# A change to a kernel

A Trainium2 kernel in Tile. Each change is traced through the code before it is run; then its result is given, and at the end why.

## The inputs

From the reference program:

~~~python
kernel_name = 'mk_adj_ffn_d1_adj_1024_ff8b70'
def setup_inputs(seed: int = 0):
    np.random.seed(seed)
    _w = jnp.asarray
    def _rec_inputs():
        import jax
        import jax.numpy as jnp
        _gk = jax.random.key(seed)
        x = -0.0002928 + 1 * jax.random.normal(jax.random.fold_in(_gk, 1), (128, 128, 1024), jnp.float32)
        _a = jax.random.bernoulli(jax.random.fold_in(_gk, 2), 0.03125, (128, 128, 128))
        adj = _a.astype(jnp.int32)
        return x, adj
    x, adj = _rec_inputs()
    def _L0_gnn_setup():
        import jax, jax.numpy as jnp
        import numpy as np
        NEG_INF = -9000000000000000.0
        ALPHA = 0.2
        H, F = (16, 64)
        key = jax.random.key(seed)
        k1, k2, k3, k4, k5 = jax.random.split(key, 5)
        B, N, D = (8, 512, 1024)
        h = jax.random.normal(k1, (B, N, D), dtype=jnp.float32)
        adj = jax.random.randint(k2, (B, N, N), 0, 2, dtype=jnp.int32)
        adj_weight = jax.random.uniform(k3, (B, N, N), dtype=jnp.float32)
        W = jax.random.normal(k4, (1, D, D), dtype=jnp.float32) * (1.414 * (6.0 / (2 * D)) ** 0.5)
        a = jax.random.normal(k5, (1, H, 2 * F, 1), dtype=jnp.float32) * 0.1
        return {'h': h, 'adj': adj, 'adj_weight': adj_weight, 'W': W, 'a': a}
    _L0_gnn_all = _L0_gnn_setup()
    _L0_gnn_in = {k: v for k, v in _L0_gnn_all.items() if k in ('W', 'a', )}
    del _L0_gnn_all
    def _L0_ffn_setup():
        import jax, jax.numpy as jnp
        import numpy as np
        B, L, H = (32, 512, 1024)
        E, R, TOP_K = (8, 16, 2)
        def _gates(cls, router_w):
            logits = jnp.einsum('bh,eh->be', cls, router_w)
            top_vals, top_idx = jax.lax.top_k(logits, TOP_K)
            mask = jnp.full_like(logits, -jnp.inf)
            rows = jnp.arange(logits.shape[0])[:, None]
            mask = mask.at[rows, top_idx].set(top_vals)
            return jax.nn.softmax(mask, axis=1)
        key = jax.random.key(seed)
        k1, k2, k3, k4 = jax.random.split(key, 4)
        x = jax.random.normal(k1, (B, L, H), dtype=jnp.float32)
        router_w = jax.random.normal(k2, (E, H), dtype=jnp.float32) * 0.02
        lora_down = jax.random.normal(k3, (E, R, H), dtype=jnp.float32) * (1.0 / np.sqrt(H))
        lora_up = jax.random.normal(k4, (E, H, R), dtype=jnp.float32) * (1.0 / np.sqrt(R))
        return {'x': x, 'router_w': router_w, 'lora_down': lora_down, 'lora_up': lora_up}
    _L0_ffn_all = _L0_ffn_setup()
    _L0_ffn_in = {k: v for k, v in _L0_ffn_all.items() if k in ('router_w', 'lora_down', 'lora_up', )}
    del _L0_ffn_all
    return {
        "x": x,
        "adj": adj,
        "L0_gnn_W": _L0_gnn_in["W"],
        "L0_gnn_a": _L0_gnn_in["a"],
        "L0_ffn_router_w": _L0_ffn_in["router_w"],
        "L0_ffn_lora_down": _L0_ffn_in["lora_down"],
        "L0_ffn_lora_up": _L0_ffn_in["lora_up"],
    }
~~~

## The kernel

This version passes the check below. Parts that the changes do not touch are left out, as marked.

~~~python
from contextlib import ExitStack
import concourse.bass as bass
import concourse.tile as tile
from concourse import mybir
from concourse.masks import make_identity
from concourse._compat import with_exitstack
F32 = mybir.dt.float32
F32R = mybir.dt.float32r
I32 = mybir.dt.int32
U32 = mybir.dt.uint32
U16 = mybir.dt.uint16
AF = mybir.ActivationFunctionType
ALU = mybir.AluOpType
AX = mybir.AxisListType
NEG_INF = -9000000000000000.0
NO_ENTRY = -3.0e38
ALPHA = 0.2
EPS = 1e-5
TINY = 1e-30
@with_exitstack
def adj_ffn_kernel(
    ctx: ExitStack,
# ... lines 23 to 35 left out
):
    nc = tc.nc
    B, N, D = x.shape
    P = 128
    KC = D // P
    KH = KC // 2
    F = 64
    H = D // F
    ER = up_t.shape[0]
    E = router_t.shape[1]
    R = ER // E
    TOP = 2
    GR = TOP * R
    HALF = 512
    NH = D // HALF
    HPH = HALF // F
    CPH = HALF // P
    NG, _, G, _ = adj.shape
    RP = P // G
    RD = D // RP
    QC = HALF // 2
    HPQ = QC // F
    QE = QC + HPQ
    assert N == P and ER == P and E == 8 and G == 4 and G * GR == P
    const = ctx.enter_context(tc.tile_pool(name="const", bufs=1))
    work = ctx.enter_context(tc.tile_pool(name="work", bufs=2))
    small = ctx.enter_context(tc.tile_pool(name="small", bufs=3))
    ps_w = ctx.enter_context(tc.tile_pool(name="ps_w", bufs=2, space=bass.MemoryType.PSUM))
    ps_m = ctx.enter_context(tc.tile_pool(name="ps_m", bufs=4, space=bass.MemoryType.PSUM))
    ctx.enter_context(tc.manual_schedule(engines={
        mybir.EngineType.PE, mybir.EngineType.DVE, mybir.EngineType.Activation,
        mybir.EngineType.Pool, mybir.EngineType.SP}))
    X, XT, MV, RSTD, WH, SC, PARTS, PH, SUMS, ATT, TT, ACC = ({} for _ in range(12))
    GRP = {}
    dram = ctx.enter_context(tc.tile_pool(name="dram", bufs=1, space=bass.MemoryType.DRAM))
    table = dram.tile([E * P, KC * R], F32, name="table")
    router_table = dram.tile([P, E * KC], F32, name="router_table")
    B11, B21, B22, T1, T2, T3, NT4 = range(7)
    w_sb = const.tile([P, 7, KH, 2, QE], F32, name="w_sb")
    BLOCK = [[B11, B21], [T1, B22]]
    MAIN, SCORES = slice(0, QC), slice(QC, QE)
    def in_two(t):
        return t.rearrange("p (j c) -> p j c", j=2)
    def load_x(q):
        for i in (2 * q, 2 * q + 1):
            X[i] = work.tile([P, D], F32, tag="x", name="xn", bufs=10)
            nc.sync.dma_start(X[i], x[i])
    def load_xt(q):
        XT[q] = work.tile([P, 2, KC, P], F32, tag="xt", name="xt")
        for t in range(2):
            nc.sync.dma_start(XT[q][:, t], x_t[2 * q + t])
    def load_adj(g):
        adj_i = work.tile([P, G, N], I32, tag="adj_i", name="adj_i", bufs=1)
        nc.sync.dma_start(adj_i, adj[g])
        adj_f = work.tile([P, G, N], F32R, tag="adj_f", name="adj_f")
        nc.gpsimd.dma_start(adj_f, adj_t[g])
        GRP[g] = {"adj_i": adj_i, "adj_f": adj_f}
    def w_at(h, k):
        return w_sb[:, BLOCK[h][k // KH], k % KH]
    a_cols = small.tile([P, 2, KC], F32, tag="a_cols", name="a_cols", bufs=1)
    nc.scalar.dma_start(a_cols, a_t)
    xt = XT[0] = work.tile([P, 2, KC, P], F32, tag="xt", name="xt")
    nc.sync.dma_start(xt[:, 0, 0:KH], x_t[0, :, 0:KH])
    for k in range(0, KH, 2):
        nc.sync.dma_start(w_sb[:, B11, k:k + 2], w[:, 0, k:k + 2])
    nc.sync.dma_start(w_sb[:, B21], w[:, 1])
    nc.sync.dma_start(xt[:, 0, KH:KC], x_t[0, :, KH:KC])
    nc.sync.dma_start(xt[:, 1], x_t[1])
    for i, b in ((2, B22), (3, T1)):
        nc.sync.dma_start(w_sb[:, b], w[:, i])
    for i in range(2):
        X[i] = work.tile([P, D], F32, tag="x", name="xn", bufs=10)
    nc.sync.dma_start(X[0], x[0])
    wt_sb = work.tile([P, KH, D], F32, tag="y_t", name="wt_sb", bufs=1)
    wt_at = [wt_sb[:, c] for c in range(KH)]
    wt_at += [work.tile([P, D], F32, tag="x", name="wt", bufs=10) for _ in range(KH)]
# ... lines 112 to 115 left out
    first_s3 = work.tile([P, 2, KH, P], F32, tag="x", name="first_s3", bufs=10)[:, 0]
    scratch = work.tile([P, D], F32, tag="x", name="scratch", bufs=10)
    router_sb = const.tile([P, E, RD], F32, name="router_sb")
    router_k = small.tile([P, E, KC], F32, tag="router_k", name="router_k", bufs=1)
    down_sb = work.tile([P, G * TOP, R, KC], F32, tag="down", name="down_sb", bufs=1)
    def load_experts():
        nc.sync.dma_start(router_sb, router_t)
        nc.sync.dma_start(router_k, router_c)
        nc.sync.dma_start(down_sb, down_t)
    mean_of, sum_of = (work.tile([P, P], F32, tag="dn", name=n) for n in ("mean_of", "sum_of"))
    nc.vector.memset(mean_of, 1.0 / D)
    nc.vector.memset(sum_of, 1.0 / 32)
    def stay_busy(n, of):
        idle = ps_m.tile([P, P], F32, tag="pm", name="idle")
        for _ in range(n):
            nc.tensor.matmul(idle, of, of, start=True, stop=True)
    stay_busy(9, mean_of)
    ident = const.tile([P, P], F32, name="ident")
    make_identity(nc, ident)
    half_pow = const.tile([P, 1], F32, name="half_pow")
    nc.vector.memset(half_pow, -0.5)
    fold = small.tile([P, H], F32, tag="fold", name="fold", bufs=1)
    nc.vector.tensor_reduce(fold, ident.rearrange("p (t h) -> p h t", t=KH)[:, 0:H], AX.X, ALU.add)
    ones = const.tile([P, P], F32, name="ones")
    nc.vector.memset(ones, 1.0)
    of_graph = const.tile([P, G], F32, name="of_graph")
    nc.vector.tensor_reduce(of_graph, ident.rearrange("p (g r) -> p g r", g=G), AX.X, ALU.add)
    slot = const.tile([P, G * TOP], F32, name="slot")
    nc.vector.tensor_reduce(slot, ident.rearrange("p (j r) -> p j r", r=R), AX.X, ALU.add)
    order = const.tile([P, E], F32, name="order")
    for e in range(E):
        nc.vector.memset(order[:, e:e + 1], float(E - e))
    own_order = const.tile([P, 1], F32, name="own_order")
    at_slot = small.tile([P, G * TOP], F32, tag="own", name="at_slot", bufs=2)
    nc.vector.tensor_tensor(at_slot, slot, order, ALU.mult)
    nc.vector.tensor_reduce(own_order, at_slot, AX.X, ALU.add)
    a_two = work.tile([P, KC, 32], F32, tag="up", name="a_two", bufs=1)
    w_mean, ROWS = [], []
    def place_a():
        nc.vector.memset(a_two, 0.0)
        for half in range(2):
            for f in range(2):
                rows, chunks = slice(f * F, (f + 1) * F), slice(half * KH, (half + 1) * KH)
                nc.vector.tensor_tensor(a_two[rows, chunks, 2 * half + f],
                                        a_cols[rows, 0, chunks], a_cols[rows, 1, chunks], ALU.add)
    def fourths(*parts):
        sizes = [rows[0].free_size() for rows in parts]
        pc = ps_m.tile([P, HALF], F32, tag="pm", name="pc")[:, 0:sum(sizes)]
# ... lines 164 to 171 left out
        part = work.tile([P, HALF], F32, tag="hp", name="part")[:, 0:at]
        nc.scalar.copy(part, pc)
        return part
    def partial_means(h):
        return fourths([w_at(h, k)[:, :, MAIN] for k in range(KC)])
    def column_means(part):
        pc = ps_m.tile([P, HALF], F32, tag="pm", name="w_mean")
        nc.tensor.matmul(pc, sum_of, part, start=True, stop=True)
        w_mean.append(in_two(pc))
    def center_block(h, b):
        part = w_sb[:, b, :, :, MAIN]
        nc.vector.tensor_tensor(part, part, w_mean[h][:, None].to_broadcast(part.shape),
                                ALU.subtract)
    def score_rows(n, half):
        if half == 0:
            ROWS.append(ps_m.tile([P, HALF], F32, tag="pm", name="rows"))
        for t in range(KH):
            c = half * KH + t
            nc.tensor.matmul(ROWS[n][t * 32:(t + 1) * 32], a_two[:, c],
                             wt_at[c][:, n * HALF:(n + 1) * HALF],
                             start=(half == 0), stop=(half == 1), tile_position=(0, t * 32))
    def center_rows():
        rows = ROWS
        sums = small.tile([P, NH], F32, tag="sums", name="sums", bufs=1)
        for n in range(NH):
            nc.vector.tensor_reduce(sums[:, n:n + 1], rows[n], AX.X, ALU.add)
        less = small.tile([P, 1], F32, tag="less", name="less", bufs=1)
        nc.vector.tensor_tensor(less, sums[:, 0:1], sums[:, 1:2], ALU.add)
        nc.vector.tensor_scalar(less, less, -1.0 / D, None, op0=ALU.mult)
        turned = work.tile([P, NH, HALF], F32, tag="tt", name="score_rows")
        for n in range(NH):
            nc.scalar.activation(turned[:, n], rows[n], AF.Identity, bias=less)
        return turned
    def turn_rows(turned):
        for u in range(2):
            pt = ps_m.tile([P, KH, P], F32, tag="pm", name="cols")
            for k in range(KH):
                nc.tensor.transpose(pt[:, k], turned[:, u, k * P:(k + 1) * P], ident)
            for half in range(2):
                nc.scalar.copy(
                    a_two[:, u * KH:(u + 1) * KH, half * HPH:(half + 1) * HPH].rearrange(
                        "p k (t f) -> p k t f", f=2),
                    pt.rearrange("p k (t r) -> p k t r", t=KH)[:, :, :, 2 * half:2 * half + 2])
    def score_columns():
        def own(u, h):
            return a_two[:, u * KH:(u + 1) * KH, h * HPH:(h + 1) * HPH].rearrange(
                "p k (j c) -> p k j c", j=2)
        of = {b: w_sb[:, b, :, :, SCORES] for b in range(7)}
# ... lines 220 to 227 left out
    def first_scores():
        ps = ps_m.tile([P, HALF], F32, tag="pm", name="ps")[:, 0:2 * P]
        for u in range(2):
            for c in range(KH):
                k = u * KH + c
                nc.tensor.matmul(ps[c * 32:(c + 1) * 32], a_two[:, k], xt[:, :, k],
                                 start=(u == 0), stop=(u == 1), tile_position=(0, c * 32))
        part = work.tile([P, 2, P], F32, tag="hp", name="part")
        nc.scalar.copy(part, ps.rearrange("p (t n) -> p t n", t=2))
        return part
    def turn_scores(part):
        ps = ps_m.tile([P, HALF], F32, tag="pm", name="ps")
        for t in range(2):
            nc.tensor.matmul(ps[:, t * H:(t + 1) * H], part[:, t], fold, start=True, stop=True)
        SC[0] = small.tile([P, 2, H], F32, tag="sc0", name="sc0", bufs=1)
        nc.scalar.copy(SC[0], ps[:, 0:2 * H].rearrange("p (t h) -> p t h", t=2))
    def table_parts():
        return fourths([down_sb.rearrange("p e r k -> p k (e r)")[:, k] for k in range(KC)])
    def router_sums():
        sums = small.tile([P, E], F32, tag="sums", name="sums", bufs=1)
        nc.vector.tensor_reduce(sums, router_sb, AX.X, ALU.add)
        return sums
    down_row = up_row = None
    def experts(part, sums):
        nonlocal down_row, up_row
        pr = ps_m.tile([P, HALF], F32, tag="pm", name="pr")
# ... lines 254 to 258 left out
        nc.vector.scalar_tensor_tensor(
            router_k, pr[:, ER:ER + E, None].to_broadcast([P, E, KC]), -1.0 / G, router_k,
            op0=ALU.mult, op1=ALU.add)
        nc.sync.dma_start(router_table, router_k.rearrange("p e k -> p (e k)"))
        down = down_sb.rearrange("p e r k -> p (e r) k")
        nc.vector.tensor_tensor(down, down, pr[:, 0:ER, None].to_broadcast([P, ER, KC]),
                                ALU.subtract)
        nc.sync.dma_start(table.rearrange("(e p) c -> p e c", p=P),
                          down_sb.rearrange("p e r k -> p e (r k)"))
        rows = work.tile([P, P], I32, tag="hp", name="rows")
        nc.gpsimd.iota(rows, pattern=[[0, G * TOP], [1, R]], base=E * R, channel_multiplier=0)
        at_r = work.tile([P, P], F32, tag="hp", name="at_r")
        nc.vector.tensor_tensor(at_r, rows, ident, ALU.mult)
        up_row = const.tile([P, 1], F32, name="up_row")
        nc.vector.tensor_reduce(up_row, at_r, AX.X, ALU.add)
        row = small.tile([P, 1], I32, tag="row", name="row", bufs=1)
        nc.gpsimd.iota(row, pattern=[[0, 1]], base=E * P, channel_multiplier=1)
        down_row = const.tile([P, 1], F32, name="down_row")
        nc.vector.tensor_copy(down_row, row)
    def stats(i, mv):
        st = small.tile([P, NH, 6], F32, tag="stats", name="stats")
        for h in range(NH):
            nc.vector.bn_stats(st[:, h, :], X[i][:, h * HALF:(h + 1) * HALF])
        nc.vector.bn_aggr(mv[:, i % 2], st)
    def rstd_of(dst, var):
        nc.gpsimd.tensor_scalar(dst, var, EPS, None, op0=ALU.add)
        nc.gpsimd.tensor_tensor(dst, dst, half_pow.to_broadcast([P, 2]), ALU.pow)
    def first_stats(i):
        q = i // 2
        if i % 2 == 0:
            MV[q] = small.tile([P, 2, 2], F32, tag="mv", name="mv")
        stats(i, MV[q])
        if i % 2:
            RSTD[q] = small.tile([P, 2], F32, tag="rstd", name="rstd")
            rstd_of(RSTD[q], MV.pop(q)[:, :, 1])
    def sums_of(i):
        q, t = divmod(i, 2)
        if t == 0:
            MV[q] = small.tile([P, 2, 6], F32, tag="row_sums", name="row_sums", bufs=2)
        mv = MV[q][:, t]
        for h in range(NH):
            nc.scalar.activation(scratch[:, h * HALF:(h + 1) * HALF],
                                 X[i][:, h * HALF:(h + 1) * HALF], AF.Identity,
                                 accum_out=mv[:, h:h + 1])
        nc.gpsimd.tensor_tensor(mv[:, 2:3], mv[:, 0:1], mv[:, 1:2], ALU.add)
        nc.gpsimd.tensor_scalar(mv[:, 3:4], mv[:, 2:3], -1.0 / D, None, op0=ALU.mult)
    def less():
        got = small.tile([P, 3], F32, tag="less", name="less", bufs=1)
        nc.gpsimd.tensor_scalar(got, MV[0][:, 0, 0:3], -1.0, None, op0=ALU.mult)
        return got
    def squares_of(q):
        for t in range(2):
            mv = MV[q][:, t]
            nc.scalar.activation(scratch, X[2 * q + t], AF.Square, bias=mv[:, 3:4],
                                 accum_out=mv[:, 4:5])
        RSTD[q] = small.tile([P, 2], F32, tag="rstd", name="rstd")
        nc.gpsimd.tensor_scalar(RSTD[q], MV.pop(q)[:, :, 4], 1.0 / D, EPS, op0=ALU.mult,
                                op1=ALU.add)
        nc.gpsimd.tensor_tensor(RSTD[q], RSTD[q], half_pow.to_broadcast([P, 2]), ALU.pow)
    def pair_sums(q):
        xt = XT[q]
        a11, a12 = xt[:, 0, 0:KH], xt[:, 0, KH:KC]
        a21, a22 = xt[:, 1, 0:KH], xt[:, 1, KH:KC]
        s1, s2, s4 = (work.tile([P, KH, P], F32, tag=n, name=n, bufs=b)
                      for n, b in (("s1", 1), ("s2", 1), ("s4", 2)))
        nc.gpsimd.tensor_tensor(s1, a21, a22, ALU.add)
        nc.gpsimd.tensor_tensor(s2, s1, a11, ALU.subtract)
        s3 = a21 if q else first_s3
        nc.gpsimd.tensor_tensor(s3, a11, a21, ALU.subtract)
        nc.gpsimd.tensor_tensor(s4, a12, s2, ALU.subtract)
        SUMS[q] = (s1, s2, s3, s4)
    def group_adj(g):
        st = GRP[g]
        nz = work.tile([P, G, N], F32, tag="hp", name="nz")
        nc.vector.tensor_scalar(nz, st["adj_i"], 0.0, None, op0=ALU.not_equal)
        n = small.tile([P, 2, G], F32, tag="n", name="n")
        nc.vector.tensor_reduce(n[:, 0], nz, AX.X, ALU.add)
        nc.gpsimd.tensor_scalar(n[:, 1], n[:, 0], -1.0, float(N), op0=ALU.mult, op1=ALU.add)
        full = small.tile([P, G], F32, tag="full", name="full")
        nc.gpsimd.tensor_scalar(full, n[:, 1], 0.0, NO_ENTRY, op0=ALU.is_equal, op1=ALU.mult)
        neg = small.tile([P, G], F32, tag="negv", name="negv")
        nc.gpsimd.tensor_scalar(neg, full, NEG_INF, None, op0=ALU.min)
        st.update(n=n, neg=neg)
    def project(q):
        xt = XT.pop(q)
        a11, a12, a22 = xt[:, 0, 0:KH], xt[:, 0, KH:KC], xt[:, 1, KH:KC]
        s1, s2, s3, s4 = SUMS.pop(q)
        wh = WH[q] = work.tile([P, 3, 2, QE], F32, tag="wh", name="wh", bufs=1)
        if q:
            SC[q] = small.tile([P, 2, HPQ], F32, tag="sc", name="sc")
        PARTS[q] = work.tile([P, 2, 2 * NH, HALF], F32R, tag="parts", name="parts", bufs=1)
        cols = slice(0, QE) if q else MAIN
        def bank():
            return ps_w.tile([P, 2, HALF], F32, tag="pw", name="pw")
        def product(dst, first, lhs, rhs, half_way=None):
            order = [(j, k) for j in range(2) for k in range(KH)]
            if q == 0:
                order.sort(key=lambda at: at[1])
            for at, (j, k) in enumerate(order):
                if half_way and at == KH:
                    half_way()
                nc.tensor.matmul(dst[:, j, cols], lhs[:, k, :], w_sb[:, rhs, k, j, cols],
                                 start=(first and k == 0), stop=(k == KH - 1),
                                 skip_group_check=not first)
        def temp(tag):
            return work.tile([P, 2, QE], F32, tag=tag, name=tag, bufs=1)
        def read(dst, src, plus):
            nc.vector.tensor_tensor(dst[:, :, cols], src[:, :, cols], plus[:, :, cols], ALU.add)
        p1, u2, u4 = (temp(n) for n in ("p1", "u2", "u4"))
        WH["p1"] = p1
        banks = {}
        def to(name):
            if name not in banks:
                banks[name] = bank()
                return banks[name], True
            return banks[name], False
        def product_1():
            product(*to("x"), a11, B11)
            nc.scalar.copy(p1[:, :, cols], banks["x"][:, :, cols])
        def product_2():
            product(*to("x"), a12, B21, None if q else keep("", column_means, "part 0")[0])
            WH[q, 0] = banks["x"]
            if q:
                high(q, 0)
                nc.scalar.copy(SC[q], banks["x"][:, :, SCORES])
        def product_6():
            product(*to("y"), s2, T2)
            read(u2, banks["y"], p1)
        def product_5():
            product(*to("y"), s1, T1)
            read(u4, banks["y"], p1)
            if q == 0:
                read(wh[:, 2], banks["z"], u4)
        def product_7():
            product(*to("z"), s3, T3, None if q else keep("", column_means, "part 1")[0])
            if q:
                read(wh[:, 2], banks["z"], u4)
        def product_3():
            product(*to("y"), s4, B22)
            read(wh[:, 0], banks["y"], p1)
        def product_4():
            product(*to("z"), a22, NT4, None if q else keep("scores", first_scores)[0])
            read(wh[:, 1], banks["z"], u2)
        for step in ((product_1, product_6, product_2, product_5, product_7, product_3, product_4)
                     if q else
                     (product_1, product_2, product_7, product_6, product_5, product_3, product_4)):
            step()
            yield
    def of_block(q, b):
        wh = WH[q][:, b - 1] if b else WH[q, 0]
        return wh[:, :, MAIN], RSTD[q][:, b // 2:b // 2 + 1]
    def high(q, b):
        block, rstd = of_block(q, b)
        nc.scalar.mul(in_two(PARTS[q][:, 0, b]), block, rstd)
    def low(q, b):
        block, rstd = of_block(q, b)
        nc.vector.scalar_tensor_tensor(in_two(PARTS[q][:, 1, b]), block, rstd,
                                       in_two(PARTS[q][:, 0, b].bitcast(F32)),
                                       op0=ALU.mult, op1=ALU.subtract)
    def attention_weights(q):
        g, first = divmod(2 * q, G)
        st = GRP[g]
        shape = [P, 2, H]
        pair = slice(first, first + 2)
        neg = st["neg"][:, pair, None].to_broadcast(shape)
        rstd = RSTD[q]
        e = small.tile(shape, F32, tag="e", name="e", bufs=2)
        blocks = e.rearrange("p t (h j c) -> p (t h) j c", h=NH, j=2)
        sc = SC.pop(q)
        for dst, raw in (((blocks[:, 1:], WH[q][:, :, :, SCORES]), (blocks[:, 0], sc)) if q
                         else ((e, sc),)):
            nc.vector.scalar_tensor_tensor(dst, raw, ALPHA, raw, op0=ALU.mult, op1=ALU.max)
        nc.vector.tensor_mul(e, e, rstd[:, :, None].to_broadcast(shape))
        m = small.tile(shape, F32, tag="m", name="m", bufs=2)
        nc.vector.tensor_tensor(m, e, neg, ALU.max)
        p = small.tile([P, 2, 2, H], F32, tag="p", name="p", bufs=2)
# ... lines 435 to 438 left out
        z = small.tile([P, 2, 2, H], F32, tag="z", name="z", bufs=2)
        nc.vector.tensor_mul(z, p, st["n"][:, :, pair, None].to_broadcast(z.shape))
        den = small.tile(shape, F32, tag="den", name="den", bufs=2)
        nc.vector.scalar_tensor_tensor(den, z[:, 0], TINY, z[:, 1], op0=ALU.add, op1=ALU.add)
        nc.vector.reciprocal(den, den)
        ATT[q] = small.tile(shape, F32, tag="att", name="att")
        nc.vector.tensor_mul(ATT[q], p[:, 0], den)
    def attend(i):
        g, t = divmod(i, G)
        q = i // 2
        PH[i] = [ps_m.tile([P, HALF], F32, tag="pm", name="ph") for _ in range(NH)]
        for h in range(NH):
            for s in range(2):
                nc.tensor.matmul(PH[i][h], GRP[g]["adj_f"][:, t, :], PARTS[q][:, s, NH * (i % 2) + h],
                                 start=(s == 0), stop=(s == 1))
    def update(i):
        att = ATT[i // 2]
        xt = X[i]
        hp = work.tile([P, D], F32, tag="hp", name="hp")
        for h, ph in enumerate(PH.pop(i)):
            nc.vector.tensor_tensor(
                hp[:, h * HALF:(h + 1) * HALF].rearrange("p (h f) -> p h f", f=F),
                ph.rearrange("p (h f) -> p h f", f=F),
                att[:, i % 2, h * HPH:(h + 1) * HPH, None].to_broadcast([P, HPH, F]),
                ALU.mult,
            )
        ex = work.tile([P, D], F32, tag="ex", name="ex", bufs=1)
        nc.scalar.activation(ex, hp, AF.Exp)
        nc.vector.scalar_tensor_tensor(xt, hp, 0.0, xt, op0=ALU.max, op1=ALU.add)
        if i < B - 2:
            nc.vector.scalar_tensor_tensor(xt, ex, 1.0, xt, op0=ALU.min, op1=ALU.add)
        else:
            acc = ACC[i] = small.tile([P, 4], F32, tag="row_sums", name="acc", bufs=2)
            nc.vector.scalar_tensor_tensor(xt, ex, 1.0, xt, op0=ALU.min, op1=ALU.add,
                                           accum_out=acc[:, 0:1])
            nc.gpsimd.tensor_scalar(acc[:, 1:2], acc[:, 0:1], -1.0 / D, None, op0=ALU.mult)
    def second_stats(i):
        g, t = divmod(i, G)
        st = GRP[g]
        if t == 0:
            for n in ("rstd", "mul", "off"):
                st[n] = small.tile([P, G], F32, tag=n + "2", name=n + "2")
        if t % 2 == 0:
            st["mv"] = small.tile([P, 2, 2], F32, tag="mv", name="mv")
        mv = st["mv"]
        if i < B - 2:
            stats(i, mv)
        else:
            acc = ACC[i]
            nc.gpsimd.tensor_scalar(mv[:, t % 2, 0:1], acc[:, 1:2], -1.0, None, op0=ALU.mult)
            nc.gpsimd.tensor_scalar(mv[:, t % 2, 1:2], acc[:, 2:3], 1.0 / D, None, op0=ALU.mult)
        if t % 2:
            rstd, mul, off = (st[n][:, t - 1:t + 1] for n in ("rstd", "mul", "off"))
            rstd_of(rstd, mv[:, :, 1])
            if t == G - 1:
                row_devs(g)
            nc.gpsimd.tensor_scalar(mul, rstd, 1.0, None, op0=ALU.add)
            nc.gpsimd.tensor_tensor(off, mv[:, :, 0], rstd, ALU.mult)
            nc.gpsimd.tensor_scalar(off, off, -1.0, -1.0, op0=ALU.mult, op1=ALU.add)
    def squares_at_end(i):
        acc = ACC[i]
        junk = work.tile([P, D], F32, tag="tt", name="junk")
        nc.scalar.activation(junk, X[i], AF.Square, bias=acc[:, 1:2], accum_out=acc[:, 2:3])
    def y_of(i):
        g, t = divmod(i, G)
        if t == 0:
            GRP[g]["y_t"] = work.tile([P, KC, G * P], F32, tag="y_t", name="y_t", bufs=1)
        return GRP[g]["y_t"][:, :, t * P:(t + 1) * P]
    def turn(i):
        halves = work.tile([P, 2, D], U16, tag="hp", name="halves")
        nc.scalar.copy(halves, X[i].bitcast(U16).rearrange("p (d s) -> p s d", s=2))
        TT[i] = work.tile([P, 2 * KC, P], U16, tag="tt", name="tt")
        nc.sync.dma_start(TT[i], halves.rearrange("p s d -> p (s d)"), transpose=True)
    def rejoin(i):
        nc.scalar.copy(y_of(i).bitcast(U16).rearrange("p k (n s) -> p s k n", s=2),
                       TT.pop(i).rearrange("p (s k) n -> p s k n", s=2))
    def turn_at_end(i):
        TT[i] = [ps_m.tile([P, CPH, P], F32, tag="pm", name="pt") for _ in range(NH)]
        for h, pt in enumerate(TT[i]):
            for c in range(CPH):
                k = h * CPH + c
                nc.tensor.transpose(pt[:, c, :], X[i][:, k * P:(k + 1) * P], ident)
    def keep_turned(i):
        y = y_of(i)
        for h, pt in enumerate(TT.pop(i)):
            (nc.vector.tensor_copy if h and i == B - 1 else nc.scalar.copy)(
                y[:, h * CPH:(h + 1) * CPH], pt)
    def join(i):
        g, t = divmod(i, G)
        nc.scalar.activation(X[i], X[i], AF.Identity, bias=GRP[g]["off"][:, t:t + 1],
                             scale=GRP[g]["mul"][:, t:t + 1])
    def first_row(i):
        g, t = divmod(i, G)
        if t == 0:
            GRP[g]["rows"] = dram.tile([G, D], F32, tag="rows", name="rows", bufs=2)
        nc.sync.dma_start(GRP[g]["rows"][t:t + 1], X[i][0:1])
    def spread_rows(g):
        st = GRP[g]
        st["row"] = small.tile([P, RD], F32, tag="first_row", name="first_row", bufs=2)
        nc.scalar.dma_start(st["row"], st["rows"].rearrange("g (c d) -> (g c) d", d=RD))
    def row_devs(g):
        st = GRP[g]
        if g < NG - 1:
            st["add"] = small.tile([P, G * E + G], F32, tag="add", name="add", bufs=1)
        nc.gpsimd.tensor_scalar(st["add"][:, G * E:], st["rstd"], ident[:, 0:1], None,
                                op0=ALU.mult)
    def row_parts(g):
        st = GRP[g]
        prod = work.tile([P, E, RD], F32, tag="hp", name="prod")
        nc.vector.tensor_tensor(prod, router_sb, st["row"][:, None].to_broadcast([P, E, RD]),
                                ALU.mult)
        part = small.tile([P, E], F32, tag="part", name="part", bufs=1)
        nc.vector.tensor_reduce(part, prod, AX.X, ALU.add)
        nc.vector.tensor_tensor(st["add"][:, 0:G * E].rearrange("p (g e) -> p g e", g=G),
                                of_graph[:, :, None].to_broadcast([P, G, E]),
                                part[:, None].to_broadcast([P, G, E]), ALU.mult)
    def turned_parts(g, last):
        st = GRP[g]
        n = 1 if last else G - 1
        if not last:
            st["add"] = small.tile([P, G * E + G], F32, tag="add", name="add", bufs=1)
        add = st["add"][:, 0:G * E].rearrange("p (g e) -> p g e", g=G)[:, G - 1:G] if last else (
            st["add"][:, 0:(G - 1) * E].rearrange("p (g e) -> p g e", e=E))
        shape = [P, n, E, KC]
        prod = work.tile(shape, F32, tag="hp", name="prod")
        router = router_all.rearrange("p (o e k) -> p o e k", o=1, e=E)
        if last:
            pieces = [(pt.rearrange("p (o c) n -> p o n c", o=1)[:, :, 0:1],
                       slice(h * CPH, (h + 1) * CPH)) for h, pt in enumerate(TT[g * G + G - 1])]
        else:
            pieces = [(st["y_t"].rearrange("p k (g n) -> p g n k", g=G)[:, 0:n, 0:1],
                       slice(0, KC))]
        for rows, k in pieces:
            part = prod[:, :, :, k]
            nc.vector.tensor_tensor(part, rows.to_broadcast(part.shape),
                                    router[:, :, :, k].to_broadcast(part.shape), ALU.mult)
        nc.vector.tensor_reduce(add, prod, AX.X, ALU.add)
    def logits(g):
        st = GRP[g]
        st["pl"] = ps_m.tile([P, HALF], F32, tag="pm", name="pl")
        st["dev"] = st["pl"][:, G * E:G * E + G]
        if g < NG - 1:
            nc.tensor.matmul(st["pl"][:, 0:G * E + G], ones, st["add"], start=True, stop=True)
            return
        nc.tensor.matmul(st["pl"][:, 0:G * E], ones, st["add"][:, 0:G * E], start=True, stop=True)
        down_dense(g, 2, 2, range(0, 5))
        st["dev"] = ps_m.tile([P, HALF], F32, tag="pm", name="dev")[:, 0:G]
        nc.tensor.matmul(st["dev"], ones, st["add"][:, G * E:], start=True, stop=True)
        down_dense(g, 2, 2, range(5, KC))
    def choose(g):
        st = GRP[g]
        shape = [P, G, E]
        lg = small.tile(shape, F32, tag="lg", name="lg", bufs=1)
        nc.vector.tensor_copy(lg, st["pl"][:, 0:G * E].rearrange("p (g e) -> p g e", g=G))
        top = small.tile([P, TOP, G], F32, tag="top", name="top", bufs=2)
        val = small.tile([P, 2, G, TOP], F32, tag="val", name="val", bufs=2)
        mark = small.tile(shape, F32, tag="mark", name="mark", bufs=2)
        by_order = order[:, None].to_broadcast(shape)
        for s in range(TOP):
            if s:
                nc.vector.tensor_tensor(mark, by_order,
                                        val[:, 0, :, 0:1].to_broadcast(shape), ALU.is_equal)
                nc.vector.scalar_tensor_tensor(lg, mark, NO_ENTRY, lg, op0=ALU.mult, op1=ALU.add)
            nc.vector.tensor_reduce(top[:, s], lg, AX.X, ALU.max)
            nc.vector.tensor_tensor(mark, lg, top[:, s, :, None].to_broadcast(shape), ALU.is_equal)
            nc.vector.tensor_tensor(mark, mark, by_order, ALU.mult)
            nc.vector.tensor_reduce(val[:, 0, :, s], mark, AX.X, ALU.max)
        pr = small.tile([P, 2, G], F32, tag="pr", name="pr", bufs=2)
        nc.vector.tensor_tensor(pr[:, 0], top[:, 1], top[:, 0], ALU.subtract)
        nc.vector.tensor_tensor(pr[:, 0], pr[:, 0], st["dev"], ALU.mult)
        st.update(val=val, pr=pr)
    def own(val, name):
        mine = small.tile([P, G * TOP], F32, tag="own", name="own", bufs=2)
        nc.vector.tensor_tensor(mine, val.rearrange("p g s -> p (g s)"), slot, ALU.mult)
        got = small.tile([P, 1], F32, tag=name, name=name)
        nc.vector.tensor_reduce(got, mine, AX.X, ALU.add)
        return got
    def ratio(g):
        pr = GRP[g]["pr"]
        nc.scalar.activation(pr[:, 1], pr[:, 0], AF.Exp)
    def weigh(g):
        st = GRP[g]
        gate, pr = st["val"][:, 1], st["pr"]
        nc.vector.tensor_scalar(gate[:, :, 0], pr[:, 1], 1.0, None, op0=ALU.add)
        nc.vector.reciprocal(gate[:, :, 0], gate[:, :, 0])
        nc.vector.tensor_mul(gate[:, :, 1], pr[:, 1], gate[:, :, 0])
        if g < NG - 1:
            st["gate"] = own(gate, "gate")
    def fetch(g):
        st = GRP[g]
        chosen = st["val"][:, 0]
        at_down = small.tile([P, G * TOP], U32, tag="at_down", name="at_down", bufs=2)
        nc.vector.tensor_scalar(at_down, chosen.rearrange("p g s -> p (g s)"), float(-P), down_row,
                                op0=ALU.mult, op1=ALU.add)
        at_up = small.tile([P, 1], U32, tag="at_up", name="at_up", bufs=2)
        nc.vector.tensor_scalar(at_up, own(chosen, "of_slot"), float(-R), up_row, op0=ALU.mult,
                                op1=ALU.add)
        st["down"] = work.tile([P, G * TOP * R, KC], F32, tag="down", name="down", bufs=1)
# ... lines 637 to 640 left out
        st["up"] = work.tile([P, D], F32, tag="up", name="up", bufs=1)
# ... lines 642 to 644 left out
    def ffn_down(g):
        st = GRP[g]
        pd = ps_m.tile([P, HALF], F32, tag="pm", name="pd")
        for k in range(KC):
            for t in range(G):
                nc.tensor.matmul(pd[t * GR:(t + 1) * GR, 0:P],
                                 st["down"][:, t * GR:(t + 1) * GR, k],
                                 st["y_t"][:, k, t * P:(t + 1) * P],
                                 start=(k == 0), stop=(k == KC - 1),
                                 tile_position=(0, t * GR))
        st["dn"] = work.tile([P, P], F32, tag="dn", name="dn")
        nc.scalar.mul(st["dn"], pd[:, 0:P], st["gate"])
    def ffn_up(part):
        g, h = part
        st = GRP[g]
        cols = slice(h * HALF, (h + 1) * HALF)
        pu = [ps_m.tile([P, HALF], F32, tag="pm", name="pu") for _ in range(G)]
# ... lines 662 to 665 left out
        for t in range(G):
            y = X[g * G + t]
            nc.vector.scalar_tensor_tensor(y[:, cols], pu[t], st["rstd"][:, t:t + 1], y[:, cols],
                                           op0=ALU.mult, op1=ALU.add)
            if h:
                nc.sync.dma_start(out[g * G + t], X.pop(g * G + t))
    block = [w_sb[:, b].rearrange("p k j c -> p (k j c)") for b in (B11, B21)]
    up_all = block[0][:, 0:D]
# ... lines 674 to 676 left out
    def load_all():
        nc.sync.dma_start(down_of_rows.rearrange("p e r k -> p e (r k)"),
                          table.rearrange("(e p) c -> p e c", p=P))
        nc.sync.dma_start(up_all, up_t)
    def load_router():
        nc.sync.dma_start(router_all, router_table)
    def order_all():
        nc.scalar.copy(down_all, down_of_rows.rearrange("p e r k -> p k e r"))
    def down_dense(g, t, n, chunks=range(8)):
        st = GRP[g]
        if "pd" not in st:
            st["pd"] = ps_w.tile([P, 2, HALF], F32, tag="pw", name="pd_all")[:, 0]
        cols = slice(t * P, (t + n) * P)
        for k in chunks:
            nc.tensor.matmul(st["pd"][:, cols], down_all[:, k].rearrange("p e r -> p (e r)"),
                             st["y_t"][:, k, cols], start=(k == 0), stop=(k == KC - 1))
    def gates_dense(g):
        st = GRP[g]
        val = st["val"].rearrange("p v g s -> p v (g s)")
        hit = small.tile([P, G * TOP], F32, tag="own", name="hit", bufs=2)
        nc.vector.tensor_scalar(hit, val[:, 0], own_order, None, op0=ALU.is_equal)
        nc.vector.tensor_tensor(hit, hit, val[:, 1], ALU.mult)
        gate = small.tile([P, G], F32, tag="gate_all", name="gate_all", bufs=1)
        nc.vector.tensor_reduce(gate, hit.rearrange("p (g s) -> p g s", g=G), AX.X, ALU.add)
        st["dn"] = work.tile([P, G, P], F32, tag="s1", name="dn_all", bufs=1)
        pd = st["pd"].rearrange("p (t n) -> p t n", t=G)
        for t in (slice(0, 1), slice(1, G)):
            nc.vector.tensor_tensor(st["dn"][:, t], pd[:, t],
                                    gate[:, t, None].to_broadcast(pd[:, t].shape), ALU.mult)
    def up_dense(g):
        st = GRP[g]
        for t in range(G):
            y = X.pop(g * G + t)
            for h in range(NH):
                cols = slice(h * HALF, (h + 1) * HALF)
                pu = ps_m.tile([P, HALF], F32, tag="pm", name="pu")
                nc.tensor.matmul(pu, st["dn"][:, t], up_all[:, cols], start=True, stop=True)
                nc.vector.scalar_tensor_tensor(y[:, cols], pu, st["rstd"][:, t:t + 1], y[:, cols],
                                               op0=ALU.mult, op1=ALU.add)
                (nc.sync, nc.scalar)[h].dma_start(out[g * G + t, :, cols], y[:, cols])
    def combine(dst, x, y, op):
        nc.vector.tensor_tensor(w_sb[:, dst, :, :, MAIN], w_sb[:, x, :, :, MAIN],
                                w_sb[:, y, :, :, MAIN], op)
    def keep_c11():
        bank = WH[0, 0]
        WH[0, 0] = work.tile([P, 2, QC], F32, tag="hp", name="c11")
        nc.scalar.copy(WH[0, 0], bank[:, :, MAIN])
    def correct(less, halves):
        c, by = (WH[0, 0], less[:, 2:3]) if halves == 2 else (WH["p1"][:, :, MAIN], less[:, 0:1])
        nc.vector.scalar_tensor_tensor(c, w_mean[0], by, c, op0=ALU.mult, op1=ALU.add)
    got = {}
    def keep(name, f, *of):
        def task():
            got[name] = f(*(got.get(o, o) for o in of))
        return (task,)
    def prepare(gaps):
        gaps[0] += [(place_a,), (pair_sums, 0)]
# ... lines 734 to 747 left out
    NQ = B // 2
    for q in range(NQ + 2):
        gaps = [[] for _ in range(8)]
        if q == 0:
            prepare(gaps)
        g, part = divmod(q - 2, 2)
        ffn = 0 <= g < NG
        if ffn and not part:
            gaps[6] += [(logits, g), (choose, g)]
            if g < NG - 1:
                gaps[6].append((fetch, g))
        if q < NQ:
            gaps[6] += [(high, q, 3), (high, q, 1)]
            gaps[7].append((high, q, 2))
        if ffn and not part:
            gaps[6].append((ratio, g))
            if g == NG - 1:
                gaps[6].append((weigh, g))
        if 0 < q <= NQ:
            i = 2 * q - 2
            gaps[0].append((attention_weights, q - 1))
            gaps[1] += [(attend, i), (update, i)]
            gaps[2].append((attend, i + 1))
            if q < NQ:
                gaps[2].append((second_stats, i))
            if q < NQ:
                gaps[3].append((second_stats, i + 1))
                gaps[2] += [(turn, i), (update, i + 1)]
                gaps[3].insert(0, (turn, i + 1))
                gaps[4].append((rejoin, i))
                gaps[5].append((rejoin, i + 1))
            else:
                gaps[2] += [(squares_at_end, i), (update, i + 1), (turn_at_end, i),
                            (keep_turned, i)]
                gaps[3] += [(squares_at_end, i + 1), (turned_parts, NG - 1, False),
                            (turn_at_end, i + 1), (stay_busy, 1, ident), (turned_parts, NG - 1, True),
                            (keep_turned, i + 1), (second_stats, i), (second_stats, i + 1)]
            gaps[5 if q < NQ else 7] += [(join, i), (join, i + 1)]
            if i < B - G:
                gaps[1].append((first_row, i))
                gaps[2].append((first_row, i + 1))
        if q + 1 < NQ:
            if q:
                gaps[3].append((first_stats, 2 * q + 2))
            gaps[4 if q else 5].append((pair_sums, q + 1))
            if q:
                gaps[4].append((first_stats, 2 * q + 3))
        if ffn and not part:
            if g < NG - 1:
                gaps[3].append((spread_rows, g))
                gaps[4].append((row_parts, g))
        if q == NQ - 1:
            gaps[1].append((load_all,))
            gaps[3].append((load_router,))
            gaps[5].append((order_all,))
        if q == NQ:
            gaps[2].insert(1, (down_dense, NG - 1, 0, 2, range(0, 4)))
            gaps[3][0:0] = [(down_dense, NG - 1, 0, 2, range(4, 8)), (stay_busy, 2, ident)]
        if ffn and part and g == NG - 1:
            gaps[0] += [(gates_dense, g), (up_dense, g)]
        elif ffn and part:
            gaps[0].append((weigh, g))
            gaps[4].insert(0, (ffn_down, g))
            gaps[5].insert(0, (ffn_up, (g, 0)))
            gaps[6].append((ffn_up, (g, 1)))
        if q % 2 == 0 and q < NQ:
            gaps[5].append((group_adj, q // 2))
            if q // 2 + 1 < NG:
                gaps[5].append((load_adj, q // 2 + 1))
        if q < NQ:
            if q:
                gaps[3].insert(0, (low, q, 0))
            gaps[6 if q else 7] += [(low, q, 3), (low, q, 1)]
        if q + 1 < NQ:
            load_xt(q + 1)
            load_x(q + 1)
        if q == 0:
            gaps[7] += [(sums_of, 2), (sums_of, 3)]
        if q == 1:
            gaps[0].append((squares_of, 1))
            gaps[5] += [keep("tables", table_parts), keep("router", router_sums)]
            gaps[7].append(keep("", experts, "tables", "router"))
        products = project(q) if q < NQ else iter(())
        for gap in gaps:
            for f, *args in gap:
                f(*args)
            next(products, None)
def kernel(x, adj, L0_gnn_W, L0_gnn_a, L0_ffn_router_w, L0_ffn_lora_down, L0_ffn_lora_up):
# ... lines 836 to 842 left out
    E, R, D = down.shape
    B, N, _ = x.shape
    P, G = 128, 4
    W = W.reshape(D, D)
# ... lines 847 to 851 left out
    laid = {
# ... lines 853 to 861 left out
        "router_t": np.tile(router.reshape(E, P // G, -1).transpose(1, 0, 2), (G, 1, 1)),
        "up_t": up.transpose(0, 2, 1).reshape(E * R, D),
    }
    nc = bacc.Bacc("TRN2", target_bir_lowering=False, num_devices=1)
    arrays, args = {}, []
    for name, v in laid.items():
        v = np.ascontiguousarray(v)
        arrays[f"in_{name}"] = v
        args.append(nc.dram_tensor(f"in_{name}", v.shape, mybir.dt.from_np(v.dtype),
                                   kind="ExternalInput").ap())
    args.append(nc.dram_tensor("out_y", x.shape, F32, kind="ExternalOutput").ap())
    with tile.TileContext(nc) as tc:
        adj_ffn_kernel(tc, *args)
    r = run_bass_kernel_spmd(nc, [arrays], core_ids=[0])
    return r.results[0]["out_y"]
~~~

## The check

Each version is built for the chip and then run in the instruction-level simulator with its race detector on. The run must end, and the outputs must be finite and agree with the reference within bounds. A version can fail by a data race, a semaphore race, a deadlock, NaN or inf, wrong values, a read of memory that it has not written, or a refusal by the build. The simulator fills memory that was never written with NaN and refuses most reads of bytes that still belong to an earlier tile. Tile gives a tile its slot at its first write; tiles of one tag take their slots in the order in which the code first writes them, while other ready work may be reordered; a deadlock over slots is found when the kernel is built.

## Change 1, to the kernel above

~~~diff
--- before.py
+++ after.py
@@ -6,6 +6,7 @@
 from concourse._compat import with_exitstack
 F32 = mybir.dt.float32
 F32R = mybir.dt.float32r
+BF16 = mybir.dt.bfloat16
 I32 = mybir.dt.int32
 U32 = mybir.dt.uint32
 U16 = mybir.dt.uint16
@@ -360,11 +361,9 @@
                 nc.tensor.matmul(dst[:, j, cols], lhs[:, k, :], w_sb[:, rhs, k, j, cols],
                                  start=(first and k == 0), stop=(k == KH - 1),
                                  skip_group_check=not first)
-        def temp(tag):
-            return work.tile([P, 2, QE], F32, tag=tag, name=tag, bufs=1)
         def read(dst, src, plus):
             nc.vector.tensor_tensor(dst[:, :, cols], src[:, :, cols], plus[:, :, cols], ALU.add)
-        p1, u2, u4 = (temp(n) for n in ("p1", "u2", "u4"))
+        p1 = work.tile([P, 2, QE], F32, tag="p1", name="p1", bufs=1)
         WH["p1"] = p1
         banks = {}
         def to(name):
@@ -383,22 +382,22 @@
                 nc.scalar.copy(SC[q], banks["x"][:, :, SCORES])
         def product_6():
             product(*to("y"), s2, T2)
-            read(u2, banks["y"], p1)
+            read(wh[:, 1], banks["y"], p1)
         def product_5():
             product(*to("y"), s1, T1)
-            read(u4, banks["y"], p1)
+            read(wh[:, 2], banks["y"], p1)
             if q == 0:
-                read(wh[:, 2], banks["z"], u4)
+                read(wh[:, 2], banks["z"], wh[:, 2])
         def product_7():
             product(*to("z"), s3, T3, None if q else keep("", column_means, "part 1")[0])
             if q:
-                read(wh[:, 2], banks["z"], u4)
+                read(wh[:, 2], banks["z"], wh[:, 2])
         def product_3():
             product(*to("y"), s4, B22)
             read(wh[:, 0], banks["y"], p1)
         def product_4():
             product(*to("z"), a22, NT4, None if q else keep("scores", first_scores)[0])
-            read(wh[:, 1], banks["z"], u2)
+            read(wh[:, 1], banks["z"], wh[:, 1])
         for step in ((product_1, product_6, product_2, product_5, product_7, product_3, product_4)
                      if q else
                      (product_1, product_2, product_7, product_6, product_5, product_3, product_4)):
@@ -465,40 +464,33 @@
         ex = work.tile([P, D], F32, tag="ex", name="ex", bufs=1)
         nc.scalar.activation(ex, hp, AF.Exp)
         nc.vector.scalar_tensor_tensor(xt, hp, 0.0, xt, op0=ALU.max, op1=ALU.add)
-        if i < B - 2:
-            nc.vector.scalar_tensor_tensor(xt, ex, 1.0, xt, op0=ALU.min, op1=ALU.add)
-        else:
-            acc = ACC[i] = small.tile([P, 4], F32, tag="row_sums", name="acc", bufs=2)
-            nc.vector.scalar_tensor_tensor(xt, ex, 1.0, xt, op0=ALU.min, op1=ALU.add,
-                                           accum_out=acc[:, 0:1])
-            nc.gpsimd.tensor_scalar(acc[:, 1:2], acc[:, 0:1], -1.0 / D, None, op0=ALU.mult)
-    def second_stats(i):
-        g, t = divmod(i, G)
-        st = GRP[g]
+        q, t = divmod(i, 2)
         if t == 0:
+            ACC[q] = small.tile([P, 3, 2], F32, tag="acc", name="acc", bufs=2)
+        acc = ACC[q][:, :, t:t + 1]
+        nc.vector.scalar_tensor_tensor(xt, ex, 1.0, xt, op0=ALU.min, op1=ALU.add,
+                                       accum_out=acc[:, 0])
+        nc.vector.tensor_scalar(acc[:, 1], acc[:, 0], -1.0 / D, None, op0=ALU.mult)
+    def squares(i):
+        acc, t = ACC[i // 2], i % 2
+        unread = work.tile([P, D], BF16, tag="unread", name="unread", bufs=1)
+        nc.scalar.activation(unread, X[i], AF.Square, bias=acc[:, 1, t:t + 1],
+                             accum_out=acc[:, 2, t:t + 1])
+    def second_stats(q):
+        g, first = divmod(2 * q, G)
+        st = GRP[g]
+        if first == 0:
             for n in ("rstd", "mul", "off"):
                 st[n] = small.tile([P, G], F32, tag=n + "2", name=n + "2")
-        if t % 2 == 0:
-            st["mv"] = small.tile([P, 2, 2], F32, tag="mv", name="mv")
-        mv = st["mv"]
-        if i < B - 2:
-            stats(i, mv)
-        else:
-            acc = ACC[i]
-            nc.gpsimd.tensor_scalar(mv[:, t % 2, 0:1], acc[:, 1:2], -1.0, None, op0=ALU.mult)
-            nc.gpsimd.tensor_scalar(mv[:, t % 2, 1:2], acc[:, 2:3], 1.0 / D, None, op0=ALU.mult)
-        if t % 2:
-            rstd, mul, off = (st[n][:, t - 1:t + 1] for n in ("rstd", "mul", "off"))
-            rstd_of(rstd, mv[:, :, 1])
-            if t == G - 1:
-                row_devs(g)
-            nc.gpsimd.tensor_scalar(mul, rstd, 1.0, None, op0=ALU.add)
-            nc.gpsimd.tensor_tensor(off, mv[:, :, 0], rstd, ALU.mult)
-            nc.gpsimd.tensor_scalar(off, off, -1.0, -1.0, op0=ALU.mult, op1=ALU.add)
-    def squares_at_end(i):
-        acc = ACC[i]
-        junk = work.tile([P, D], F32, tag="tt", name="junk")
-        nc.scalar.activation(junk, X[i], AF.Square, bias=acc[:, 1:2], accum_out=acc[:, 2:3])
+        rstd, mul, off = (st[n][:, first:first + 2] for n in ("rstd", "mul", "off"))
+        acc = ACC.pop(q)
+        nc.gpsimd.tensor_scalar(rstd, acc[:, 2], 1.0 / D, EPS, op0=ALU.mult, op1=ALU.add)
+        nc.gpsimd.tensor_tensor(rstd, rstd, half_pow.to_broadcast([P, 2]), ALU.pow)
+        if first:
+            row_devs(g)
+        nc.gpsimd.tensor_scalar(mul, rstd, 1.0, None, op0=ALU.add)
+        nc.gpsimd.tensor_tensor(off, acc[:, 1], rstd, ALU.mult)
+        nc.gpsimd.tensor_scalar(off, off, -1.0, None, op0=ALU.add)
     def y_of(i):
         g, t = divmod(i, G)
         if t == 0:
@@ -769,19 +761,16 @@
             gaps[1] += [(attend, i), (update, i)]
             gaps[2].append((attend, i + 1))
             if q < NQ:
-                gaps[2].append((second_stats, i))
-            if q < NQ:
-                gaps[3].append((second_stats, i + 1))
-                gaps[2] += [(turn, i), (update, i + 1)]
-                gaps[3].insert(0, (turn, i + 1))
+                gaps[2] += [(turn, i), (update, i + 1), (squares, i)]
+                gaps[3] += [(turn, i + 1), (squares, i + 1), (second_stats, q - 1)]
                 gaps[4].append((rejoin, i))
                 gaps[5].append((rejoin, i + 1))
             else:
-                gaps[2] += [(squares_at_end, i), (update, i + 1), (turn_at_end, i),
+                gaps[2] += [(squares, i), (update, i + 1), (turn_at_end, i),
                             (keep_turned, i)]
-                gaps[3] += [(squares_at_end, i + 1), (turned_parts, NG - 1, False),
+                gaps[3] += [(squares, i + 1), (turned_parts, NG - 1, False),
                             (turn_at_end, i + 1), (stay_busy, 1, ident), (turned_parts, NG - 1, True),
-                            (keep_turned, i + 1), (second_stats, i), (second_stats, i + 1)]
+                            (keep_turned, i + 1), (second_stats, q - 1)]
             gaps[5 if q < NQ else 7] += [(join, i), (join, i + 1)]
             if i < B - G:
                 gaps[1].append((first_row, i))
~~~

### Trace

1. Hunks in order.
 - `BF16` is defined.
 - `project`: `temp`, `u2` and `u4` go, and `p1` is allocated directly (tag "p1", bufs=1).
 - `product_6` writes `wh[:, 1]` and `product_5` writes `wh[:, 2]`. The later sums with bank `z` are in place.
 - `update`: every pair gets `ACC[q]`, a [P,3,2] F32 tile of tag "acc", bufs=2. `accum_out` is used for every i, and the minus-mean moves from Pool to DVE.
 - `squares(i)` replaces `squares_at_end`, with a bf16 tile of tag "unread", bufs=1.
 - `second_stats(q)` works on a pair without bn_stats and without tag "mv".
 - Schedule: gaps 2 and 3 are changed, for q < NQ and for q == NQ.

2. Space. "u2" and "u4" were 2*260*4 = 2080 bytes each, 4160 together. "unread" adds 1024*2 = 2048 bytes and "acc" adds 2 slots of 24 bytes, padded. The total falls.

3. Values for q > 0, order 1, 6, 2, 5, 7, 3, 4. Does a bank state reach the wrong slice? `p1` is x after product 1. Product 6 opens y, and `read(wh[:, 1], banks["y"], p1)` stores the old u2. Product 5 adds to y, and `wh[:, 2]` stores the old u4. Product 7 opens z, then `read(wh[:, 2], banks["z"], wh[:, 2])` gives z + u4. Product 3 fills `wh[:, 0]`. Product 4 adds to z and `wh[:, 1]` becomes z + u2. No other product writes those slices in between, so the sums are unchanged.

4. Values for q = 0, order 1, 2, 7, 6, 5, 3, 4, with `cols` = MAIN. Product 7 fills z and reads nothing. Product 6 writes `wh[:, 1]`. Product 5 writes `wh[:, 2]` and then adds z, which holds product 7 alone, as before. Columns 256 to 260 of `wh` stay unwritten, and the q = 0 branch of `attention_weights` uses `(e, sc)` only. `p1` is read at the same places, so a `correct` in the hidden part of `prepare` keeps its relation to those reads.

5. Is the in-place `tensor_tensor` legal? The operands are PSUM in0, SBUF in1 and SBUF out, all F32. Only one input is in PSUM, as the Trainium skill's PSUM page demands. Output and in1 are the same pattern exactly; a PSUM operand excludes the two-port modes whose half-split breaks partial overlaps. Element by element it is sound.

6. Does anyone read a half-made `wh`? `high(q, 3)` sits in gap 6 and reads `wh[:, 2]`, finished by product 7 (step index 4, after gap 4). `high(q, 1)` reads `wh[:, 0]`, finished at index 5. `high(q, 2)` is in gap 7, after product 4 at index 6. `low(q, 3)` and `low(q, 1)` are in gap 6 or 7. All follow the final writes in code order, and Tile makes the waits.

7. "wh" has bufs=1 and its first write for q > 0 moves from product 7 (index 4) to product 6 (index 1). Can this wait for a later reader of `WH[q-1]`? The printed readers are `high`/`low` of q-1 in gaps 6 and 7 of the trip before, and `attention_weights(q-1)` in gap 0. `low(q, 2)` has no printed call. Its result is needed by `attend(i + 1)` in gap 2, and the printed list building adds none in gaps 1 or 2, so the hidden lines of `attention_weights` are the place left for it; that is gap 0 as well. The new write comes on DVE after gap 1. Its release depends only on instructions earlier in each queue, so no cycle arises there.

8. `ACC` by hand. Trip q = 1: `update(0)` makes `ACC[0]`, t = 0, and `acc` is [P,3,1]; `acc[:, 0]` is [P,1], written by `accum_out`, then `acc[:, 1]` holds -sum/D. `update(1)` fills column 1. `squares(0)` reads `acc[:, 1, 0:1]` and writes `acc[:, 2, 0:1]`; `squares(1)` does column 1. `second_stats(0)` pops `ACC[0]`. Middle trip q = 30: i = 58, `ACC[29]`, popped by `second_stats(29)`. Last, q = 64: i = 126, `ACC[63]`, popped by `second_stats(63)`. All six columns are written before the Pool reads. Each slot is freed in gap 3 of its own trip, so two slots suffice.

9. DVE reads `acc[:, 0]` straight after the accumulator writes it. The Trainium skill's VectorE page warns that an accumulator followed by its use on the same engine is stale without a semaphore. Tile tracks this read after write and supplies the wait. The ACT bias is likewise a tracked cross-engine read.

10. `squares`: `unread` is written by ACT and never read. Its successor takes the slot after that same-engine write ends. Is the bf16 output a low-precision accumulation? `accum_out` goes to an F32 tile, and the activation-table page says the accumulator adds fp32 results. Only the discarded copy is bf16. Whether the builder inspects the main output's dtype is not shown, so a small doubt remains.

11. Formulae. rstd = (sumsq/D + EPS)^-0.5 on centred squares, the same population variance. `off` = (-mean)*rstd - 1, equal to the old `mean*rstd*-1 - 1`. The Pool operands are SBUF [P,2] slices, and mult/add and pow are forms already present in `squares_of`.

12. `row_devs` with `first` = 2: q even gives first 0 and allocates `rstd`, `mul`, `off`; q odd gives first 2. At the call all four `rstd` columns are written. In the last group `st["add"]` comes from `turned_parts(NG-1, False)`, which stands ahead of `second_stats` in gap 3. `logits` is in gap 6, later.

13. Gap order for q < NQ. `gaps[3]` is empty when the new line appends, so `turn(i + 1)` stays first apart from the inserted `low(q, 0)`. Tag "hp" still goes update, turn, update, turn. ACT order is turn(i), Exp(i+1), squares(i), turn(i+1), squares(i+1); each waits only on earlier DVE work. `X[i]` is overwritten by `join` in gap 5 or 7, after `squares` and `turn`, and `off`/`mul` exist from gap 3. `first_row` follows `update` in both gaps.

14. Removed tags: "mv" now serves `first_stats` alone, "row_sums" serves `sums_of` alone, and "tt" loses `junk`. Each removal relaxes slots and leaves no remaining name without a writer.

15. Weighing: no fault was met. The riskiest new access is the early write of `wh[:, 1]` into the single slot, closed by `gaps[0].append((attention_weights, q - 1))`, which precedes product 6. The bf16 discard beside an fp32 accumulator is the other small doubt. The forecast is that the version passes.

Verdict before the run: it passes the check (chance of passing: 87 in 100).

### Result

The version passed the check. It also gave the right result on a Trainium2 chip.

## Why change 1 passed

A near version was refused by the build:

~~~text
AssertionError: Activation output 0 (unread_127): the access pattern [[1, 128], [0, 1024]] ([step, count] pairs, steps in elements) names some elements more than once. No semaphore wait can go between two writes of one instruction, and bass does not define which of them stays (an accumulating DMA loses additions). Name each element once, or split the instruction into several, each waiting for the one before to complete.
  line 863, in kernel: adj_ffn_kernel(tc, *args)
  line 822, in adj_ffn_kernel: f(*args)
  line 477, in squares: nc.scalar.activation(unread.to_broadcast([P, D]), X[i], AF.Square, bias=acc[:, 1, t:t + 1],
~~~

From that version to this one:

~~~diff
--- before.py
+++ after.py
@@ -7,4 +7,5 @@
 F32 = mybir.dt.float32
 F32R = mybir.dt.float32r
+BF16 = mybir.dt.bfloat16
 I32 = mybir.dt.int32
 U32 = mybir.dt.uint32
@@ -133,6 +134,4 @@
     ident = const.tile([P, P], F32, name="ident")
     make_identity(nc, ident)
-    unread = const.tile([P, 1], F32, name="unread")
-    unread = const.tile([P, 1], F32, name="unread")
     half_pow = const.tile([P, 1], F32, name="half_pow")
     nc.vector.memset(half_pow, -0.5)
@@ -472,8 +471,9 @@
         nc.vector.scalar_tensor_tensor(xt, ex, 1.0, xt, op0=ALU.min, op1=ALU.add,
                                        accum_out=acc[:, 0])
-        nc.gpsimd.tensor_scalar(acc[:, 1], acc[:, 0], -1.0 / D, None, op0=ALU.mult)
+        nc.vector.tensor_scalar(acc[:, 1], acc[:, 0], -1.0 / D, None, op0=ALU.mult)
     def squares(i):
         acc, t = ACC[i // 2], i % 2
-        nc.scalar.activation(unread.to_broadcast([P, D]), X[i], AF.Square, bias=acc[:, 1, t:t + 1],
+        unread = work.tile([P, D], BF16, tag="unread", name="unread", bufs=1)
+        nc.scalar.activation(unread, X[i], AF.Square, bias=acc[:, 1, t:t + 1],
                              accum_out=acc[:, 2, t:t + 1])
     def second_stats(q):
~~~

The place that could most easily have broken is the discarded full-size output of the Square in `squares`. Only `accum_out=acc[:, 2, t:t + 1]` is wanted, yet the instruction must still write 1024 elements per partition somewhere. The line that keeps it right is `unread = work.tile([P, D], BF16, tag="unread", name="unread", bufs=1)`: each of the 1024 elements has its own address, and bf16 halves the cost to 2048 bytes per partition.

The near version wrote to `unread.to_broadcast([P, D])` over a `[P, 1]` tile. The message gives that pattern as `[[1, 128], [0, 1024]]`, a step of 0 with count 1024, and refuses it because one instruction names an element more than once. The rule comes from the message.

The bf16 output does not lower the sum: the Trainium skill's page on activation tables says the accumulator adds the fp32 results, and `acc` is F32. The in-place reads such as `read(wh[:, 2], banks["z"], wh[:, 2])` use identical input and output patterns and keep the old sums. The near version's other differing line, `nc.gpsimd.tensor_scalar(acc[:, 1], ...)` becoming `nc.vector.tensor_scalar`, is not blamed by the message.

The trace in hindsight. The forecast was right. Step 10 decided it: a full `[P, D]` bf16 output beside an F32 `accum_out`. It examined the dtype, not whether the output names each element once, which is what the near version broke. The result settles its doubt about the builder and the bf16 output, and the early write of `wh[:, 1]` in step 7.

Step 14 holds in the printed code: tag "row_sums" is left to `sums_of`, tag "mv" to `first_stats`, and tag "tt" to `turn` and the tile named `score_rows`. Recounted: 4160 bytes removed, 2048 added by `unread`, slices and pops right. Two steps are loose, without harm to the forecast. Step 6 says that product 7 finishes `wh[:, 2]`, which is so only for q > 0; for q = 0 product 5 does, at the same index 4. Step 13 says that each ACT instruction "waits only on earlier DVE work", but `halves` in `turn` takes one of the two slots of tag "hp", so its copy can also wait for the transposing DMA that reads an earlier `halves`.

Step 7 leaned on left-out lines of `attention_weights` for `low(q, 2)`; step 4 on `prepare`.

To carry over. When an activation is kept only for its accumulator, check that its discarded output still names each element once, with no step of 0 over a count above 1, and that the accumulator tile itself is F32.
